# Rework of the opening and closing schedules of the two-attention-block kernel: head order, bank choice, early statistics for image 1, and a separate table for the last full round

A Trainium2 kernel in raw Bass, reviewed for correctness before it was run.

## The reference

~~~python
import numpy as np
import jax
import jax.numpy as jnp
def _softmax(x, axis=-1):
    return jax.nn.softmax(x, axis=axis)
def _gelu(x):
    return jax.nn.gelu(x, approximate=True)
def _silu(x):
    return jax.nn.silu(x)
def _sigmoid(x):
    return jax.nn.sigmoid(x)
def _layernorm(x, axis=-1, eps=1e-05):
    m = jnp.mean(x, axis=axis, keepdims=True)
    v = jnp.var(x, axis=axis, keepdims=True)
    return (x - m) / jnp.sqrt(v + eps)
def _scatter_add(tgt, idx, src, axis=0):
    return tgt.at[idx].add(src)
def _segment_sum(src, seg, n):
    return jax.ops.segment_sum(src, seg, n)
kernel_name = 'mk_conv_seq_d2_conv_nchw256_r2_d65dff'
def setup_inputs(seed: int=0):
    np.random.seed(seed)
    _w = jnp.asarray
    def _rec_inputs():
        import jax
        import jax.numpy as jnp
        _gk = jax.random.key(seed)
        x = -0.0002928 + 1 * jax.random.normal(jax.random.fold_in(_gk, 1), (16, 128, 32, 32), jnp.float32)
        return x
    x = _rec_inputs()
    def _L0_conv_setup():
        import jax, jax.numpy as jnp
        import numpy as np
        from math import sqrt
        DIM = 128
        HEADS = 4
        GROUPS = min(DIM // 4, 32)
        EPS = 1e-06
        def _group_norm(x, scale, bias):
            B, C, H, W = x.shape
            xg = x.reshape(B, GROUPS, C // GROUPS, H, W)
            mean = xg.mean(axis=(2, 3, 4), keepdims=True)
            var = xg.var(axis=(2, 3, 4), keepdims=True)
            xg = (xg - mean) * jax.lax.rsqrt(var + EPS)
            x = xg.reshape(B, C, H, W)
            return x * scale[None, :, None, None] + bias[None, :, None, None]
        def _lin_ch(x, W, b):
            return jnp.einsum('bchw,cd->bdhw', x, W) + b[None, :, None, None]
        key = jax.random.key(seed)
        ks = jax.random.split(key, 10)
        B, C, H, W = (16, DIM, 32, 32)
        x = jax.random.normal(ks[0], (B, C, H, W), dtype=jnp.float32)
        s = 1.0 / sqrt(C)
        inp = {'x': x, 'gn_scale': jnp.ones((C,), jnp.float32), 'gn_bias': jnp.zeros((C,), jnp.float32), 'Wq': jax.random.normal(ks[1], (C, C), jnp.float32) * s, 'bq': jnp.zeros((C,), jnp.float32), 'Wk': jax.random.normal(ks[2], (C, C), jnp.float32) * s, 'bk': jnp.zeros((C,), jnp.float32), 'Wv': jax.random.normal(ks[3], (C, C), jnp.float32) * s, 'bv': jnp.zeros((C,), jnp.float32), 'Wp': jax.random.normal(ks[4], (C, C), jnp.float32) * s, 'bp': jnp.zeros((C,), jnp.float32)}
        return inp
    _L0_conv_all = _L0_conv_setup()
    _L0_conv_in = {k: v for k, v in _L0_conv_all.items() if k in ('gn_scale', 'gn_bias', 'Wq', 'bq', 'Wk', 'bk', 'Wv', 'bv', 'Wp', 'bp')}
    del _L0_conv_all
    def _L1_conv_setup():
        import jax, jax.numpy as jnp
        import numpy as np
        NUM_GROUPS = 8
        EPS = 1e-05
        def _group_norm(x, w, b):
            B, C, H, W = x.shape
            g = NUM_GROUPS
            xg = x.reshape(B, g, C // g, H, W)
            mean = jnp.mean(xg, axis=(2, 3, 4), keepdims=True)
            var = jnp.var(xg, axis=(2, 3, 4), keepdims=True)
            xn = (xg - mean) * jax.lax.rsqrt(var + EPS)
            xn = xn.reshape(B, C, H, W)
            return xn * w[None, :, None, None] + b[None, :, None, None]
        key = jax.random.key(seed)
        ks = jax.random.split(key, 4)
        B, C, H, W = (4, 128, 32, 32)
        x = jax.random.normal(ks[0], (B, C, H, W), dtype=jnp.float32)
        gn_w = jnp.ones((C,), dtype=jnp.float32)
        gn_b = jnp.zeros((C,), dtype=jnp.float32)
        qkv_w = jax.random.normal(ks[1], (3 * C, C), dtype=jnp.float32) * (1.0 / np.sqrt(C))
        qkv_b = jnp.zeros((3 * C,), dtype=jnp.float32)
        proj_w = jax.random.normal(ks[2], (C, C), dtype=jnp.float32) * (1.0 / np.sqrt(C))
        proj_b = jnp.zeros((C,), dtype=jnp.float32)
        return {'x': x, 'gn_w': gn_w, 'gn_b': gn_b, 'qkv_w': qkv_w, 'qkv_b': qkv_b, 'proj_w': proj_w, 'proj_b': proj_b}
    _L1_conv_all = _L1_conv_setup()
    _L1_conv_in = {k: v for k, v in _L1_conv_all.items() if k in ('gn_w', 'gn_b', 'qkv_w', 'qkv_b', 'proj_w', 'proj_b')}
    del _L1_conv_all
    return {'x': x, 'L0_conv_gn_scale': _L0_conv_in['gn_scale'], 'L0_conv_gn_bias': _L0_conv_in['gn_bias'], 'L0_conv_Wq': _L0_conv_in['Wq'], 'L0_conv_bq': _L0_conv_in['bq'], 'L0_conv_Wk': _L0_conv_in['Wk'], 'L0_conv_bk': _L0_conv_in['bk'], 'L0_conv_Wv': _L0_conv_in['Wv'], 'L0_conv_bv': _L0_conv_in['bv'], 'L0_conv_Wp': _L0_conv_in['Wp'], 'L0_conv_bp': _L0_conv_in['bp'], 'L1_conv_gn_w': _L1_conv_in['gn_w'], 'L1_conv_gn_b': _L1_conv_in['gn_b'], 'L1_conv_qkv_w': _L1_conv_in['qkv_w'], 'L1_conv_qkv_b': _L1_conv_in['qkv_b'], 'L1_conv_proj_w': _L1_conv_in['proj_w'], 'L1_conv_proj_b': _L1_conv_in['proj_b']}
def reference(x, L0_conv_gn_scale, L0_conv_gn_bias, L0_conv_Wq, L0_conv_bq, L0_conv_Wk, L0_conv_bk, L0_conv_Wv, L0_conv_bv, L0_conv_Wp, L0_conv_bp, L1_conv_gn_w, L1_conv_gn_b, L1_conv_qkv_w, L1_conv_qkv_b, L1_conv_proj_w, L1_conv_proj_b):
    import jax
    import jax.numpy as jnp
    def _L0_conv_ref(x, gn_scale, gn_bias, Wq, bq, Wk, bk, Wv, bv, Wp, bp):
        import jax, jax.numpy as jnp
        import numpy as np
        from math import sqrt
        DIM = 128
        HEADS = 4
        GROUPS = min(DIM // 4, 32)
        EPS = 1e-06
        def _group_norm(x, scale, bias):
            B, C, H, W = x.shape
            xg = x.reshape(B, GROUPS, C // GROUPS, H, W)
            mean = xg.mean(axis=(2, 3, 4), keepdims=True)
            var = xg.var(axis=(2, 3, 4), keepdims=True)
            xg = (xg - mean) * jax.lax.rsqrt(var + EPS)
            x = xg.reshape(B, C, H, W)
            return x * scale[None, :, None, None] + bias[None, :, None, None]
        def _lin_ch(x, W, b):
            return jnp.einsum('bchw,cd->bdhw', x, W) + b[None, :, None, None]
        B, C, H, W = x.shape
        dh = C // HEADS
        _x = _group_norm(x, gn_scale, gn_bias)
        q = _lin_ch(_x, Wq, bq).reshape(B, HEADS, dh, H, W)
        k = _lin_ch(_x, Wk, bk).reshape(B, HEADS, dh, H, W)
        v = _lin_ch(_x, Wv, bv).reshape(B, HEADS, dh, H, W)
        scores = jnp.einsum('bhdxy,bhdij->bhxyij', q, k) / sqrt(C)
        scores = scores.reshape(B, HEADS, H, W, H * W)
        weights = jax.nn.softmax(scores, axis=-1).reshape(B, HEADS, H, W, H, W)
        h = jnp.einsum('bhxyij,bhdij->bhdxy', weights, v).reshape(B, C, H, W)
        h = _lin_ch(h, Wp, bp)
        ret = (x + h) / sqrt(2.0)
        return ret
    def _L1_conv_ref(x, gn_w, gn_b, qkv_w, qkv_b, proj_w, proj_b):
        import jax, jax.numpy as jnp
        import numpy as np
        NUM_GROUPS = 8
        EPS = 1e-05
        def _group_norm(x, w, b):
            B, C, H, W = x.shape
            g = NUM_GROUPS
            xg = x.reshape(B, g, C // g, H, W)
            mean = jnp.mean(xg, axis=(2, 3, 4), keepdims=True)
            var = jnp.var(xg, axis=(2, 3, 4), keepdims=True)
            xn = (xg - mean) * jax.lax.rsqrt(var + EPS)
            xn = xn.reshape(B, C, H, W)
            return xn * w[None, :, None, None] + b[None, :, None, None]
        B, C, H, W = x.shape
        N = H * W
        h = _group_norm(x, gn_w, gn_b)
        h_flat = h.reshape(B, C, N).transpose(0, 2, 1)
        qkv = jnp.einsum('bnc,oc->bno', h_flat, qkv_w) + qkv_b
        q, k, v = jnp.split(qkv, 3, axis=-1)
        scale = 1.0 / jnp.sqrt(jnp.asarray(C, dtype=x.dtype))
        scores = jnp.einsum('bnc,bmc->bnm', q, k) * scale
        attn = jax.nn.softmax(scores, axis=-1)
        out = jnp.einsum('bnm,bmc->bnc', attn, v)
        out = jnp.einsum('bnc,oc->bno', out, proj_w) + proj_b
        out = out.transpose(0, 2, 1).reshape(B, C, H, W)
        return out + x
    def _gn(v, G=32, eps=1e-05):
        B_, C_, H_, W_ = v.shape
        g = v.reshape(B_, G, C_ // G, H_, W_)
        m = jnp.mean(g, axis=(2, 3, 4), keepdims=True)
        s = jnp.var(g, axis=(2, 3, 4), keepdims=True)
        return ((g - m) / jnp.sqrt(s + eps)).reshape(v.shape)
    def _ln_c(v, eps=1e-06):
        m = jnp.mean(v, axis=1, keepdims=True)
        s = jnp.var(v, axis=1, keepdims=True)
        return (v - m) / jnp.sqrt(s + eps)
    def _ln_t(v, eps=1e-05):
        m = jnp.mean(v, axis=-1, keepdims=True)
        s = jnp.var(v, axis=-1, keepdims=True)
        return (v - m) / jnp.sqrt(s + eps)
    def _to_tokens(v):
        B_, C_, H_, W_ = v.shape
        return v.reshape(B_, C_, H_ * W_).transpose(0, 2, 1)
    def _from_tokens(t, like):
        B_, C_, H_, W_ = like.shape
        return t.transpose(0, 2, 1).reshape(B_, C_, H_, W_)
    x = _L0_conv_ref(x, L0_conv_gn_scale, L0_conv_gn_bias, L0_conv_Wq, L0_conv_bq, L0_conv_Wk, L0_conv_bk, L0_conv_Wv, L0_conv_bv, L0_conv_Wp, L0_conv_bp)
    x = _L1_conv_ref(x, L1_conv_gn_w, L1_conv_gn_b, L1_conv_qkv_w, L1_conv_qkv_b, L1_conv_proj_w, L1_conv_proj_b)
    return x
_drawn_inputs = setup_inputs
def setup_inputs(seed=0):
    import zlib
    import numpy as np
    out = dict(_drawn_inputs(seed))
    spreads = {'L0_conv_gn_scale': (1.0, 0.6),
     'L0_conv_gn_bias': (0.0, 0.1),
     'L0_conv_bq': (0.0, 0.8),
     'L0_conv_bk': (0.0, 0.8),
     'L0_conv_bv': (0.0, 0.1),
     'L0_conv_bp': (0.0, 0.1),
     'L1_conv_gn_w': (1.0, 0.2),
     'L1_conv_gn_b': (0.0, 0.1),
     'L1_conv_qkv_b': (0.0, 0.1),
     'L1_conv_proj_b': (0.0, 0.1)}
    factors = {}
    for name, (base, spread) in spreads.items():
        noise = np.random.default_rng([zlib.crc32(name.encode()), seed]).standard_normal(out[name].shape)
        drawn = base * np.exp(spread * noise) if base else spread * noise
        out[name] = jnp.asarray(drawn.astype(out[name].dtype))
    for name, factor in factors.items():
        out[name] = (out[name] * factor).astype(out[name].dtype)
    return out
~~~

## The kernel before

This version passed the check below.

Parts that the change does not touch are left out, as marked.

~~~python
from contextlib import ExitStack
import math
import concourse.bass as bass
from concourse import mybir
F32 = mybir.dt.float32
F32R = mybir.dt.float32r
ALU = mybir.AluOpType
ACT = mybir.ActivationFunctionType
AX = mybir.AxisListType
C = 128
N = 1024
HALF = 512
KT = N // C
HEADS = 4
DH = C // HEADS
SPLIT = 3 * DH
STEPS = 2 * KT
NVEC = 12
RING = 4
SCALE = 1.0 / math.sqrt(C)
EPS = (1e-6, 1e-5)
WQ, WK, WV, WP = range(4)
GAMMA, BETA, BQ, BK, BV, BP = range(6)
GAPS = 4 * STEPS
MAXES = 2 * KT * HEADS
FIRST = MAXES // 2
def folded(pieces):
    out = []
    for name, arg, offset, *at in pieces:
        for back in range(4):
            here = [g - GAPS * back if g is not None and g // GAPS == back else None for g in at]
            if any(g is not None for g in here):
                out.append((name, arg, offset - back, *here))
    return out
TILE_GAPS, TILE_FIRST = 8, 41
def tile_pieces(t, first):
    return [("score1", (t, 0), 0, first, None, None),
            ("score1", (t, 1), 0, first + 1, None, None),
            ("max1", t, 0, None, None, first + 1),
            ("exp1", t, 0, None, first + 1, None),
            ("rinv", t, 0, None, None, first + 3),
            ("turn", t, 0, first + 3, first + 3, None),
            ("pv1a", t, 0, first + 5, first + 6, None),
            ("pv1b", t, 0, first + 6, None, None)]
BLOCK1 = [(p[0], p[1], -1) + p[3:] for t in range(KT) for p in tile_pieces(t, TILE_FIRST + TILE_GAPS * t)] + [
    ("out", 0, -1, GAPS + 13, None, GAPS + 13), ("out", 1, -1, GAPS + 42, None, GAPS + 43),
]
VALUES = [("pv", n, 0, 8 * n + 11, None, None) for n in range(STEPS // 2)]
MAX_EARLY = (
# ... lines 50 to 52 left out
MAX_LATE = (
# ... lines 54 to 56 left out
MAX_AT = sorted([(g, 0) for g in MAX_EARLY] + [(g, 1) for g in MAX_LATE])
EARLY_MAX = [("max", n, 1, g, None, g) for n, (g, late) in enumerate(MAX_AT) if not late]
LATE_MAX = [("max", n, 1, g, None, g) for n, (g, late) in enumerate(MAX_AT) if late]
SHIFTS = [
    ("gather", 0, 1, None, None, 55), ("shift", 0, 1, 58, None, 58), ("gather", 1, 1, None, None, GAPS + 24),
    ("shift", 1, 1, GAPS + 28, None, GAPS + 28),
]
NEXT0 = [
    ("stats0", 0, 2, None, None, 40), ("mean0", 0, 2, 46, None, 46), ("var0", 0, 2, 49, None, 49),
    ("affine0", 0, 2, None, None, 61), ("norm0", 0, 2, None, GAPS + 1, None),
    ("q0", 0, 2, GAPS + 5, GAPS + 5, GAPS + 5), ("q0", 1, 2, GAPS + 5, GAPS + 5, GAPS + 5),
    ("k0", 0, 2, GAPS + 6, GAPS + 6, GAPS + 8), ("k0", 1, 2, GAPS + 7, GAPS + 7, GAPS + 8),
    ("v0", 0, 2, GAPS + 11, GAPS + 11, None), ("v0", 1, 2, GAPS + 20, GAPS + 20, None),
]
CHAIN = [
    ("save", 0, 0, None, 34, None), ("sums", 0, 0, 45, 45, None), ("recip", (0, 0), 0, None, None, 49),
    ("recip", (0, 1), 0, None, None, 52), ("recip", (0, 2), 0, None, None, 54), ("recip", (0, 3), 0, None, None, 57),
    ("proj", 0, 0, 61, None, 61), ("stats1", 0, 0, None, None, 62), ("save", 1, 0, None, GAPS + 2, None),
    ("sums", 1, 0, GAPS + 7, GAPS + 7, None), ("recip", (1, 0), 0, None, None, GAPS + 10),
    ("recip", (1, 1), 0, None, None, GAPS + 11), ("recip", (1, 2), 0, None, None, GAPS + 15),
    ("recip", (1, 3), 0, None, None, GAPS + 15), ("proj", 1, 0, GAPS + 19, None, GAPS + 19),
    ("stats1", 1, 0, None, None, GAPS + 20), ("mean1", 0, 0, GAPS + 22, None, GAPS + 22),
    ("var1", 0, 0, GAPS + 23, None, GAPS + 24), ("affine1", 0, 0, None, None, GAPS + 27),
    ("norm1", 0, 0, None, GAPS + 31, None), ("q1", 0, 0, GAPS + 36, GAPS + 36, GAPS + 37),
    ("q1", 1, 0, GAPS + 36, GAPS + 36, GAPS + 37), ("k1", 0, 0, GAPS + 38, GAPS + 38, GAPS + 39),
    ("k1", 1, 0, GAPS + 38, GAPS + 38, GAPS + 39), ("v1", 0, 0, GAPS + 40, GAPS + 40, None),
    ("v1", 1, 0, GAPS + 41, GAPS + 41, None),
]
ROUND = folded(EARLY_MAX + BLOCK1 + VALUES + CHAIN + NEXT0 + SHIFTS + LATE_MAX)
ADD_THEN = {
    2: (("scale", 1, -1),), 4: (("form", 0, 0),), 6: (("rstd", 1, -1),), 20: (("rstd", 0, 2), ("scale", 0, 0),),
}
HEAD = [
    ("norm0", 0, 0, None, 4, None),
    ("q0", 0, 0, 5, 5, 6), ("q0", 1, 0, 5, 5, 6), ("k0", 0, 0, 7, 7, 8), ("k0", 1, 0, 7, 7, 8),
    ("v0", 0, 0, 9, 9, None), ("v0", 1, 0, 9, 9, None),
] + [("max", n, 0, 10 + n, None, 10 + n) for n in range(FIRST)] + [
    ("stats0", 0, 1, None, None, 20), ("mean0", 0, 1, 24, None, 24), ("var0", 0, 1, 28, None, 28),
    ("affine0", 0, 1, None, None, 10 + FIRST),
    ("gather", 0, 0, None, None, 10 + FIRST), ("shift", 0, 0, 11 + FIRST, None, 11 + FIRST)]
HEAD_GAPS = 12 + FIRST
FIRST_MAX = [g for g in (*range(4), *range(10, 22)) for _ in range(2)]
ROUND_FIRST = [p for p in ROUND if p[0] not in ("max", "gather", "shift") or p[2]] + [
    ("max", FIRST + n, 0, g, None, g) for n, g in enumerate(FIRST_MAX)] + [
    ("gather", 1, 0, None, None, 22), ("shift", 1, 0, 23, None, 23)]
DIRECT = 2
LAST_TILE, LAST_FIRST, LAST_SPACE = 3, 3, 4
def last_tile_pieces(t, offset, first):
    return [("score1", (t, 0), offset, first, None, None), ("score1", (t, 1), offset, first, None, None),
            ("max1", t, offset, None, None, first), ("exp1", t, offset, None, first + 1, None),
            ("rinv", t, offset, None, None, first + 2), ("turn", t, offset, first + 5, first + 5, None),
            ("pv1a", t, offset, first + 10, first + 10, None), ("pv1b", t, offset, first + 10, None, None)]
def tile_of(piece):
    return piece[1][0] if piece[0] == "score1" else piece[1]
LAST_TILES = [(t, -2) for t in range(LAST_TILE, KT)] + [(t, -1) for t in range(KT)]
LAST_AT = {tile: LAST_FIRST + LAST_SPACE * n for n, tile in enumerate(LAST_TILES)}
LAST_BLOCK1 = [p for tile in LAST_TILES for p in last_tile_pieces(*tile, LAST_AT[tile])]
ROUND_LAST = [p for p in folded(BLOCK1) if p[2] == -2 and p[0] != "out" and tile_of(p) < LAST_TILE
              ] + [p for p in folded(VALUES) if p[2] == -1] + LAST_BLOCK1 + [
    ("out", 0, -2, LAST_AT[3, -2] + 11, None, LAST_AT[3, -2] + 11),
    ("out", 1, -2, LAST_AT[KT - 1, -2] + 11, None, LAST_AT[KT - 1, -2] + 11),
    ("out", 0, -1, LAST_AT[3, -1] + 11, None, LAST_AT[3, -1] + 11),
    ("out", 1, -1, LAST_AT[KT - 1, -1] + 11, None, LAST_AT[KT - 1, -1] + 11),
    ("save", 1, -1, None, 4, None), ("sums", 1, -1, 4, 4, None), ("recip", (1, 0), -1, None, None, 5),
    ("recip", (1, 1), -1, None, None, 5), ("recip", (1, 2), -1, None, None, 5), ("recip", (1, 3), -1, None, None, 5),
    ("proj", 1, -1, 9, None, 9), ("stats1", 1, -1, None, None, 9),
    ("mean1", 0, -1, 11, None, 11), ("var1", 0, -1, 12, None, 12), ("affine1", 0, -1, None, None, 14),
    ("norm1", 0, -1, None, 14, None),
    ("q1", 0, -1, 20, 20, 20), ("q1", 1, -1, 20, 20, 20), ("k1", 0, -1, 21, 21, 21), ("k1", 1, -1, 21, 21, 21),
    ("v1", 0, -1, 30, 30, None), ("v1", 1, -1, 30, 30, None),
]
LAST_GAPS = LAST_AT[KT - 1, -1] + 12
PE, SC, VE = 3, 4, 5
BANKED = {"max": VE, "q0": VE, "k0": VE, "q1": VE, "k1": VE, "v0": SC, "v1": SC, "mean0": VE, "var0": VE, "mean1": VE,
          "var1": VE, "shift": VE, "sums": SC, "proj": VE, "out": VE}
IN_ACC = ("q0", "k0", "q1", "k1")
def rounds_of(images):
    return [("head", 0, HEAD_GAPS)] + [("round", i, GAPS if i < images else LAST_GAPS) for i in range(images + 1)]
def pieces_of(kind, i, engine, gap, images):
    table = HEAD if kind == "head" else ROUND_FIRST if i == 0 else ROUND_LAST if i == images else ROUND
    return [(p[0], p[1], i + p[2]) for p in table if p[engine] == gap and 0 <= i + p[2] < images]
def all_pieces(engine, images):
    out, before = [], 0
    for kind, i, gaps in rounds_of(images):
        out += [(piece, before + gap) for gap in range(gaps) for piece in pieces_of(kind, i, engine, gap, images)]
        before += gaps
    return out
def head_maximum(piece):
    return piece[0] == "max" and piece[2] == 0 and piece[1] < FIRST
BANKS = 5
FIRST_PIECES = [(("mean0", 0, 0), -1), (("var0", 0, 0), -1)]
def bank_uses(images):
    back = {VE: dict(all_pieces(VE, images)), SC: dict(all_pieces(SC, images))}
    uses, counts, last, free = {}, [[0, 0] for _ in range(BANKS)], [None] * BANKS, [(-1, 0)] * BANKS
    for piece, _ in FIRST_PIECES + all_pieces(PE, images):
        if piece[0] in BANKED:
            shared = (0, 1, 3, 4) if head_maximum(piece) else (0, 1)
            b = 2 if piece[0] in IN_ACC and piece[1] == 0 else min(shared, key=lambda n: free[n])
            uses[piece] = (b, sum(counts[b]), counts[b][0], counts[b][1], last[b])
            last[b] = BANKED[piece[0]]
            free[b] = (back[last[b]].get(piece, -1), len(uses))
            counts[b][0 if last[b] == VE else 1] += 1
    return uses
def bass_two_attention_blocks(nc, x, weights, vectors, constants, out):
    images = x.shape[0]
    x_dram = x.rearrange("b c h w -> b c (h w)")
    out_dram = out.rearrange("b c h w -> b c (h w)")
    uses = bank_uses(images)
    TWO_SETS = KT * (images - 2) + LAST_TILE
    def bank_of(piece):
        return uses[piece][0]
    def filled(piece):
        return uses[piece][1] + 1
    def given_back(piece):
        return uses[piece][2 if BANKED[piece[0]] == VE else 3] + 1
    def tile_set(j, t):
        return (t - LAST_TILE) % 2 if KT * j + t >= TWO_SETS else 0
    def tiles_before(j, t):
        T = KT * j + t
# ... lines 176 to 180 left out
    with ExitStack() as ctx:
        def sb(name, shape, dt=F32):
            return ctx.enter_context(nc.sbuf_tensor(name, shape, dt))
        def ps(name, shape, dt=F32):
            return ctx.enter_context(nc.psum_tensor(name, shape, dt))
        def sem(name):
            return ctx.enter_context(nc.semaphore(name))
# ... lines 188 to 197 left out
        minus_half = sb("minus_half", [C, 1])
        xin = sb("xin", [C, N])
        x1 = sb("x1", [C, 3, N])
        xh = sb("xh", [C, N])
        part = [sb(n, [C, N], F32R) for n in ("q_hi", "q_lo", "k_hi", "k_lo")]
        part1 = [sb(n, [C, N], F32R) for n in ("q1_hi", "q1_lo", "k1_hi", "k1_lo")]
        qs = sb("q_stack", [C, 3, HEADS, HALF], F32R)
        ks = sb("k_stack", [C, 2, HEADS, N], F32R)
        v0 = sb("v0", [C, 2, KT, C])
        v1 = sb("v1", [C, KT, C])
        probs = sb("probs", [C, RING, HEADS, HALF])
        sum0 = sb("sum0", [C, 2, HEADS, HALF])
# ... lines 210 to 223 left out
        DIFF, NEGMEAN, VARIN, VAREPS, RSTD, GAIN, OFFSET = range(7)
        parts_dram = nc.dram_tensor("parts_dram", (4, C, N), F32).ap()
# ... lines 226 to 232 left out
        prep_pool = sem("prep_pool")
        xin_loaded = sem("xin_loaded")
        x1_loaded = sem("x1_loaded")
        x1_formed = sem("x1_formed")
        bank_full = [sem(f"bank_full{b}") for b in range(BANKS)]
        bank_free = [{VE: sem(f"bank_free_ve{b}"), SC: sem(f"bank_free_sc{b}")} for b in range(BANKS)]
        gn_step = [sem(f"gn_step{b}") for b in range(2)]
        GN_STEPS = 5
# ... lines 241 to 247 left out
        STACK_DMAS = 3
# ... lines 249 to 254 left out
        ADDS = 2 * (KT - 1)
# ... lines 256 to 267 left out
        PREP_PE, PREP_VE = 4, 9
# ... lines 269 to 273 left out
        def max_of(n):
            return n // FIRST * 4 + n // 4 % 4, n // 16 % 2, n % 4
        def halves(h):
            return slice(HALF * h, HALF * (h + 1))
        def tile(t):
            return slice(C * t, C * (t + 1))
        def head(h):
            return slice(DH * h, DH * (h + 1))
        def score_bank(i, index):
# ... lines 283 to 285 left out
        def score1_pair(j, t):
            return scores[:, 0:2, :].rearrange("p b n -> p (b n)") if tile_set(j, t) else scores1[:, :]
        def out1(j, t):
            return scores[:, 2, 0:C] if KT * j + t >= TWO_SETS else scores1[:, 0:C]
        def probs1_of(j, t):
            return probs[:, 0, 0:2, :].rearrange("p h n -> p (h n)") if tile_set(j, t) else probs1[:, :]
        def turned_of(j, t):
            return probs[:, 0, 2:4, :].rearrange("p h n -> p (h n)") if tile_set(j, t) else turned[:, :]
        def has0(i):
            return 0 <= i < images
        block = ctx.enter_context(nc.Block())
        @block.sync
        def _(sp):
            sp.dma_start(xin[:, :], x_dram[0]).then_inc(xin_loaded, 16)
            sp.dma_start(wts[:, :, :], weights).then_inc(const_loaded, 16)
            def load_x(i):
                sp.wait_ge(norm_done[0], i)
                sp.dma_start(xin[:, :], x_dram[i]).then_inc(xin_loaded, 16)
            def put_parts(i):
                for n, which in enumerate(("q0", "k0")):
                    sp.wait_ge(hi_done[0], 4 * i + 2 * n + 2)
                    sp.dma_start(parts_dram[2 * n], part[2 * n][:, :].bitcast(F32)).then_inc(parts_out[n], 16)
                    for piece in [(which, h, i) for h in range(2)]:
                        sp.wait_ge(bank_free[bank_of(piece)][VE], given_back(piece))
                    sp.dma_start(parts_dram[2 * n + 1], part[2 * n + 1][:, :].bitcast(F32)).then_inc(parts_out[n], 16)
            def stack_queries(i, half):
                sp.wait_ge(parts_out[0], 32 * (i + 1))
                if 2 * i + half >= 3:
                    sp.wait_ge(score_full, 4 * KT * (2 * i + half - 2) + (half == 0))
                for group, k in enumerate((0, 1, 0)):
                    sp.dma_start(qs[DH * group:DH * (group + 1), q_half(i, half), :, :].bitcast(F32),
                                 parts_dram[k][:, halves(half)].rearrange("(h r) n -> r h n", h=HEADS)).then_inc(
                                     stacked_q[half], 16)
            def stack_keys(i, half):
                sp.wait_ge(parts_out[1], 32 * (i + 1))
                for group, k in enumerate((2, 2, 3)):
                    sp.dma_start(ks[DH * group:DH * (group + 1), i % 2, :, halves(half)].bitcast(F32),
                                 parts_dram[k][:, halves(half)].rearrange("(h r) n -> r h n", h=HEADS)).then_inc(
                                     stacked_k[half], 16)
            def load_shift(i, half):
                piece = ("shift", half, i)
                sp.wait_ge(bank_free[bank_of(piece)][VE], given_back(piece))
                sp.dma_start(qs[SPLIT:SPLIT + 1, q_half(i, half), :, :].rearrange(
                    "p h (t n) -> p (h t) n", n=C).bitcast(F32), neg[:, :].bitcast(F32)).then_inc(shift_loaded, 16)
            def store(i, half):
                piece = ("out", half, i)
                sp.wait_ge(bank_free[bank_of(piece)][VE], given_back(piece))
                sp.dma_start(out_dram[i][:, halves(half)], x1[:, i % 3, halves(half)]).then_inc(stored, 16)
            load_x(1)
            put_parts(0)
            stack_queries(0, 0)
            stack_keys(0, 0)
            stack_keys(0, 1)
            stack_queries(0, 1)
            for i in range(3):
                sp.dma_start(x1[:, i, :], x_dram[i]).then_inc(x1_loaded, 16)
            load_shift(0, 0)
            for i in range(images):
                if has0(i + 2):
                    load_x(i + 2)
                if has0(i + 1):
                    put_parts(i + 1)
                    stack_queries(i + 1, 0)
                    stack_keys(i + 1, 0)
                    stack_keys(i + 1, 1)
                if i >= 2:
                    store(i - 2, 0)
                load_shift(i, 1)
                if has0(i + 1):
                    stack_queries(i + 1, 1)
                if i >= 2:
                    store(i - 2, 1)
                if i >= 2 and has0(i + 1):
                    sp.wait_ge(stored, 32 * (i - 1))
                    sp.dma_start(x1[:, (i + 1) % 3, :], x_dram[i + 1]).then_inc(x1_loaded, 16)
                if has0(i + 1):
                    load_shift(i + 1, 0)
            for i in range(images - 2, images):
                for half in range(2):
                    store(i, half)
            sp.wait_ge(stored, 32 * images)
        @block.gpsimd
        def _(pool):
            pool.memset(ones[:, :], 1.0).then_inc(prep_pool, 1)
            pool.wait_ge(prep_pool, 1)
            pool.memset(minus_half[:, :], -0.5).then_inc(prep_pool, 1)
            pool.wait_ge(prep_pool, 2)
            def rstd(b, i):
                piece = (f"var{b}", 0, i)
                pool.wait_ge(bank_free[bank_of(piece)][VE], given_back(piece))
                pool.tensor_tensor(gn[b][:, RSTD:RSTD + 1], gn[b][:, VAREPS:VAREPS + 1], minus_half[:, :],
                                   ALU.pow).then_inc(rstd_done[b], 1)
            def form_x1(i):
                pool.wait_ge(x1_loaded, 16 * (i + 1))
                pool.tensor_scalar(x1[:, i % 3, :], x1[:, i % 3, :], math.sqrt(0.5), proj_bias[:, 0:1], ALU.mult,
                                   ALU.add).then_inc(x1_formed, 1)
            def scale(half, i):
                pool.wait_ge(recip_done, 4 * (2 * i + half + 1))
                pool.wait_ge(saved, 2 * i + half + 1)
                pool.tensor_tensor(mix[:, halves(half)], mix[:, halves(half)], rb[:, halves(half)],
                                   ALU.mult).then_inc(scaled, 1)
            def add(i, half, kt, two):
                pool.wait_ge(exp_done, 4 * (STEPS * i + KT * half + kt) + 2 * two + 2)
                total = sum0[:, half, 2 * two:2 * two + 2, :]
                if kt == 1:
                    pool.wait_ge(pv_done, STEPS * i + KT * half + 1)
                else:
                    pool.wait_ge(added[two], block_of(i, half, kt))
                pool.tensor_tensor(total, total, probs[:, ring_slot(i, half, kt), 2 * two:2 * two + 2, :],
                                   ALU.add).then_inc(added[two], 1)
            rstd(0, 0)
            pool.wait_ge(rstd_done[0], 1)
            pool.memset(ks[SPLIT:C, :, :, :].bitcast(F32), 1.0).then_inc(prep_pool, 1)
            pool.wait_ge(prep_pool, 3)
            rstd(0, 1)
            pool.wait_ge(prep_ve, PREP_VE)
            for i in range(images):
                for n in range(2 * ADDS - (2 * DIRECT if i == images - 1 else 0)):
                    half, kt, two = n // ADDS, n // 2 % (KT - 1) + 1, n % 2
                    add(i, half, kt, two)
                    for piece, arg, offset in ADD_THEN.get(n, ()):
                        if has0(i + offset):
                            if piece == "form":
                                form_x1(i + offset)
                            elif piece == "scale":
                                scale(arg, i + offset)
                            else:
                                rstd(arg, i + offset)
            scale(1, images - 1)
            rstd(1, images - 1)
        @block.scalar
        def _(act):
            def exp(i, index):
                n, h = divmod(index, 4)
                half, kt = divmod(n, KT)
                if h == 0 and kt == 0:
                    if i:
                        piece = ("sums", half, i - 1)
                        act.wait_ge(bank_full[bank_of(piece)], filled(piece))
                elif h == 0 and block_of(i, half, kt) >= RING:
                    before = block_of(i, half, kt) - RING
                    bi, rest = divmod(before, 2 * (KT - 1))
# ... lines 428 to 432 left out
                act.activation(dst, score_bank(i, index), ACT.Exp).then_inc(exp_done, 1)
            def save(i, half):
                act.wait_ge(pv_done, STEPS * i + KT * (half + 1))
                if i:
                    piece = ("proj", half, i - 1)
                    act.wait_ge(bank_full[bank_of(piece)], filled(piece))
                act.copy(mix[:, halves(half)], acc[:, :]).then_inc(saved, 1)
            def exp1(j, t):
                act.wait_ge(negmax_done, KT * j + t + 1)
                if KT * j + t:
# ... lines 443 to 445 left out
            def evict(j, t):
                act.wait_ge(turned_full, KT * j + t + 1)
                if KT * j + t:
                    act.wait_ge(pv1_done, tiles_before(j, t))
                act.copy(turned_of(j, t), score1_pair(j, t)).then_inc(evicted, 1)
            def oevict(j, t):
                act.wait_ge(pv1_done, KT * j + t + 1)
                act.wait_ge(rinv_done, KT * j + t + 1)
                if j:
                    before = ("out", t // 4, j - 1)
                    act.wait_ge(bank_full[bank_of(before)], filled(before))
                act.activation(mixed1[:, t, :], out1(j, t), ACT.Identity,
                               scale=rowinv[:, t:t + 1]).then_inc(oevicted, 1)
            def norm(b, i):
                act.wait_ge(affine_done[b], i + 1)
                before = ("v1", 1, i - 3) if b == 0 else ("v0", 1, min(i + 2, images - 1))
                if before[2] >= 0:
                    act.wait_ge(bank_full[bank_of(before)], filled(before))
                elif i:
                    before = ("v0", 1, i - 1)
                    act.wait_ge(bank_full[bank_of(before)], filled(before))
                src = xin[:, :] if b == 0 else x1[:, i % 3, :]
                act.activation(xh[:, :], src, ACT.Identity, bias=gn[b][:, OFFSET:OFFSET + 1],
                               scale=gn[b][:, GAIN:GAIN + 1]).then_inc(norm_done[b], 1)
            def high(b, which, half, i):
                piece = ("qk"[which] + str(b), half, i)
                p = bank_of(piece)
                act.wait_ge(bank_full[p], filled(piece))
                if (which, half) == (0, 0) and i and b == 0:
                    if i == 1:
                        act.wait_ge(rowmax_done, 1)
                    for stacked in (*stacked_q, *stacked_k):
                        act.wait_ge(stacked, 16 * STACK_DMAS * i)
                elif (which, half) == (0, 0) and i:
                    act.wait_ge(score1_full, 2 * KT * i)
                bias = bq_scaled[:, b:b + 1] if which == 0 else vec(b, BK)
                act.activation((part, part1)[b][2 * which][:, halves(half)], banks[p][:, :], ACT.Identity,
                               bias=bias).then_inc(hi_done[b], 1)
            def value(b, half, i):
                piece = (f"v{b}", half, i)
                p = bank_of(piece)
                act.wait_ge(bank_full[p], filled(piece))
                if b == 0 and half == 0 and i >= 2:
                    act.wait_ge(pv_done, STEPS * (i - 1))
                if b == 1 and half == 0 and i:
                    act.wait_ge(pv1_done, KT * i)
                dst = v0[:, i % 2, :, :] if b == 0 else v1[:, :, :]
                act.copy(dst[:, 4 * half:4 * half + 4, :].rearrange("p t n -> p (t n)"),
                         banks[p][:, :]).then_inc(bank_free[p][SC], 1)
            def row_sums(i, half):
                piece = ("sums", half, i)
                p = bank_of(piece)
                act.wait_ge(bank_full[p], filled(piece))
# ... lines 499 to 505 left out
            act.wait_ge(prep_ve, PREP_VE)
            for kind, i, gaps in rounds_of(images):
                for gap in range(gaps):
                    if kind == "round" and has0(i):
                        exp(i, gap)
                    for name, arg, img in pieces_of(kind, i, SC, gap, images):
                        if name == "turn":
                            evict(img, arg)
                        elif name == "pv1a":
                            oevict(img, arg)
                        elif name == "exp1":
                            exp1(img, arg)
                        elif name == "save":
                            save(img, arg)
                        elif name in ("norm0", "norm1"):
                            norm(int(name[-1]), img)
                        elif name in ("q0", "q1", "k0", "k1"):
                            high(int(name[-1]), "qk".index(name[0]), arg, img)
                        elif name in ("v0", "v1"):
                            value(int(name[-1]), arg, img)
                        elif name == "sums":
                            row_sums(img, arg)
        @block.vector
        def _(dve):
            def col(b, n):
                return gn[b][:, n:n + 1]
            def half_stats(b, half, i):
                if b == 1:
                    piece = ("proj", half, i)
                    dve.wait_ge(bank_free[bank_of(piece)][VE], given_back(piece))
                elif half == 0:
                    dve.wait_ge(xin_loaded, 16 * (i + 1))
                src = xin[:, :] if b == 0 else x1[:, i % 3, :]
                dve.bn_stats(stats[b][:, half, :], src[:, halves(half)]).then_inc(gn_step[b], 1)
                if half:
                    dve.wait_ge(gn_step[b], GN_STEPS * i + 2)
                    dve.bn_aggr(mv[b][:, :], stats[b][:, :, :]).then_inc(gn_step[b], 1)
            def group_mean(b, i):
                piece = (f"mean{b}", 0, i)
                p = bank_of(piece)
                dve.wait_ge(bank_full[p], filled(piece))
                dve.tensor_tensor(col(b, DIFF), mv[b][:, 0:1], banks[p][:, 0:1], ALU.subtract)
                dve.tensor_scalar(col(b, NEGMEAN), banks[p][:, 0:1], -1.0, None,
                                  ALU.mult).then_inc(bank_free[p][VE], 1)
                dve.wait_ge(bank_free[p][VE], given_back(piece))
                dve.tensor_scalar(col(b, VARIN), col(b, DIFF), col(b, DIFF), mv[b][:, 1:2], ALU.mult,
                                  ALU.add).then_inc(gn_step[b], 1)
            def group_var(b, i):
# ... lines 554 to 573 left out
            def maximum(n, i):
                piece = ("max", n, i)
                p = bank_of(piece)
                t, half, h = max_of(n)
                dve.wait_ge(bank_full[p], filled(piece))
                dve.tensor_reduce(halfmax[:, h, t, half:half + 1], banks[p][:, :], AX.X,
                                  ALU.max).then_inc(bank_free[p][VE], 1)
            def gather(half, i):
                for n in range(2):
                    piece = ("max", FIRST * (half + 1) - 1 - n, i)
                    dve.wait_ge(bank_free[bank_of(piece)][VE], given_back(piece))
                tiles = slice(KT // 2 * half, KT // 2 * (half + 1))
                dve.tensor_reduce(rowmax[:, half, :].rearrange("p (h t) -> p h t", h=HEADS),
                                  halfmax[:, :, tiles, :], AX.X, ALU.max).then_inc(rowmax_done, 1)
            def shift(half, i):
                piece = ("shift", half, i)
                p = bank_of(piece)
                dve.wait_ge(bank_full[p], filled(piece))
                if 2 * i + half:
                    dve.wait_ge(shift_loaded, 16 * (2 * i + half))
                dve.tensor_scalar(neg[:, :], banks[p][0:HEADS * KT // 2, 0:C], -1.0, None,
                                  ALU.mult).then_inc(bank_free[p][VE], 1)
            def recip(half, quarter, i):
                if quarter == 0:
                    piece = ("sums", half, i)
                    dve.wait_ge(bank_free[bank_of(piece)][SC], given_back(piece))
                cut = rb[:, HALF * half + C * quarter:HALF * half + C * (quarter + 1)]
                dve.reciprocal(cut, cut).then_inc(recip_done, 1)
            def residual(half, i):
                piece = ("proj", half, i)
                p = bank_of(piece)
                dve.wait_ge(bank_full[p], filled(piece))
                dve.wait_ge(x1_formed, i + 1)
                res = x1[:, i % 3, halves(half)]
                dve.tensor_tensor(res, banks[p][:, :], res, ALU.add).then_inc(bank_free[p][VE], 1)
            def max1(j, t):
                dve.wait_ge(score1_full, 2 * (KT * j + t + 1))
                dve.tensor_reduce(negmax[:, t:t + 1], score1_pair(j, t), AX.X, ALU.max,
                                  negate=True).then_inc(negmax_done, 1)
            def rinv(j, t):
                dve.wait_ge(exp1_done, KT * j + t + 1)
                dve.reciprocal(rowinv[:, t:t + 1], rowsum[:, t:t + 1]).then_inc(rinv_done, 1)
            def output(half, j):
                piece = ("out", half, j)
                p = bank_of(piece)
                dve.wait_ge(bank_full[p], filled(piece))
                res = x1[:, j % 3, halves(half)]
                dve.scalar_tensor_tensor(out=res, in0=banks[p][:, :], scalar=proj_bias[:, 1:2], in1=res,
                                         op0=ALU.add, op1=ALU.add).then_inc(bank_free[p][VE], 1)
# ... lines 623 to 638 left out
            dve.tensor_copy(wv_proj[:, :], scores1[:, HALF:HALF + C]).then_inc(prep_ve, 1)
            for kind, i, gaps in rounds_of(images):
                for gap in range(gaps):
                    for name, arg, img in pieces_of(kind, i, VE, gap, images):
                        if name == "max":
                            maximum(arg, img)
                        elif name == "stats0":
                            half_stats(0, 0, img)
                            half_stats(0, 1, img)
                        elif name == "stats1":
                            half_stats(1, arg, img)
                        elif name in ("mean0", "mean1"):
                            group_mean(int(name[-1]), img)
                        elif name in ("var0", "var1"):
                            group_var(int(name[-1]), img)
                        elif name in ("affine0", "affine1"):
                            affine(int(name[-1]), img)
                        elif name in ("q0", "q1", "k0", "k1"):
                            low(int(name[-1]), "qk".index(name[0]), arg, img)
                        elif name == "gather":
# ... lines 659 to 672 left out
        def _(pe):
            def score(i, index):
# ... lines 675 to 685 left out
                pe.matmul(score_bank(i, index), ks[0:SPLIT + 1, i % 2, h, tile(kt)],
                          qs[0:SPLIT + 1, q_half(i, half), h, :], start=True, stop=True).then_inc(score_full, 1)
            def pv(i, n):
                half, kt = divmod(n, KT)
                if n == 0:
# ... lines 691 to 704 left out
            def score1(j, t, half):
                if t == 0 and half == 0:
                    for piece in [(which, h, j) for which in ("q1", "k1") for h in range(2)]:
                        pe.wait_ge(bank_free[bank_of(piece)][VE], given_back(piece))
                    if j == 0:
                        for n in range(FIRST):
                            pe.wait_ge(bank_free[bank_of(("max", n, 0))][VE], given_back(("max", n, 0)))
                T = KT * j + t
                if half == 0 and T == TWO_SETS + 1:
# ... lines 714 to 720 left out
                pe.matmul(dst, q_lo[:, tile(t)], k_hi[:, halves(half)], start=False,
                          stop=True).then_inc(score1_full, 1)
            def turn(j, t):
                pe.wait_ge(exp1_done, KT * j + t + 1)
                for kt in range(KT):
# ... lines 726 to 740 left out
            def work(piece):
# ... lines 742 to 745 left out
                if p == 2 and (name == "q1" or i):
                    pe.wait_ge(saved, 2 * (i - 1) if name[-1] == "0" else min(2 * i + 3, 2 * images))
                dst = banks[p]
                b = int(name[-1]) if name[-1] in "01" else 0
                if name == "max":
# ... lines 751 to 760 left out
                    if arg % FIRST == 0:
                        pe.wait_ge(stacked_q[arg // FIRST], 16 * STACK_DMAS * (i + 1))
                    if arg in (0, FIRST // 2) or (arg, i) == (FIRST, 0):
                        pe.wait_ge(stacked_k[half], 16 * STACK_DMAS * (i + 1))
# ... lines 765 to 826 left out
def kernel(**inputs):
# ... lines 828 to 846 left out
    args = [nc.dram_tensor(n, v.shape, mybir.dt.from_np(v.dtype), kind="ExternalInput").ap() for n, v in arrays.items()]
    out = nc.dram_tensor("out_0_dram", a["x"].shape, F32, kind="ExternalOutput").ap()
# ... lines 849 to 851 left out
~~~

## The change

The change shortens the start and the end of the pipeline. Image 1's group-norm statistics move to the start of the head and read an early copy of the image in `x1` slot 1. The first image's projections may also use the idle `scores1` banks, and its value projections move in among the maxima. The last full round gets its own table, `ROUND_END`, which finishes block 1 of image 13 and starts two tiles of image 14.

~~~diff
--- before.py
+++ after.py
@@ -86,22 +86,35 @@
 ADD_THEN = {
     2: (("scale", 1, -1),), 4: (("form", 0, 0),), 6: (("rstd", 1, -1),), 20: (("rstd", 0, 2), ("scale", 0, 0),),
 }
 HEAD = [
-    ("norm0", 0, 0, None, 4, None),
-    ("q0", 0, 0, 5, 5, 6), ("q0", 1, 0, 5, 5, 6), ("k0", 0, 0, 7, 7, 8), ("k0", 1, 0, 7, 7, 8),
-    ("v0", 0, 0, 9, 9, None), ("v0", 1, 0, 9, 9, None),
+    ("norm0", 0, 0, None, 0, None), ("stats0", 0, 1, None, None, 0),
+    ("q0", 0, 0, 1, 1, 1), ("k0", 0, 0, 2, 2, 2), ("mean0", 0, 1, 3, None, 3), ("k0", 1, 0, 4, 4, 4),
+    ("q0", 1, 0, 5, 5, 5), ("var0", 0, 1, 6, None, 6),
 ] + [("max", n, 0, 10 + n, None, 10 + n) for n in range(FIRST)] + [
-    ("stats0", 0, 1, None, None, 20), ("mean0", 0, 1, 24, None, 24), ("var0", 0, 1, 28, None, 28),
-    ("affine0", 0, 1, None, None, 10 + FIRST),
+    ("v0", 0, 0, 18, 18, None), ("v0", 1, 0, 19, 19, None), ("affine0", 0, 1, None, None, 20),
     ("gather", 0, 0, None, None, 10 + FIRST), ("shift", 0, 0, 11 + FIRST, None, 11 + FIRST)]
 HEAD_GAPS = 12 + FIRST
-FIRST_MAX = [g for g in (*range(4), *range(10, 22)) for _ in range(2)]
-ROUND_FIRST = [p for p in ROUND if p[0] not in ("max", "gather", "shift") or p[2]] + [
+FIRST_MAX = [*range(4), *(g for g in range(10, 24) for _ in range(2))]
+ROUND_FIRST = [p for p in ROUND if (p[0] not in ("max", "gather", "shift") or p[2]) and p[:3] != ("pv", 0, 0)] + [
+    ("pv", 0, 0, 8, None, None)] + [
     ("max", FIRST + n, 0, g, None, g) for n, g in enumerate(FIRST_MAX)] + [
-    ("gather", 1, 0, None, None, 22), ("shift", 1, 0, 23, None, 23)]
+    ("gather", 1, 0, None, None, 24), ("shift", 1, 0, 25, None, 25)]
+END_AT = {(KT - 5 + n, -2): g for n, g in enumerate((1, 9, 18, 27, 36))}
+END_AT.update({(0, -1): 46, (1, -1): 55})
+def end_tile_pieces(t, offset, first):
+    return [("score1", (t, 0), offset, first, None, None), ("score1", (t, 1), offset, first + 1, None, None),
+            ("max1", t, offset, None, None, first + 1), ("exp1", t, offset, None, first + 1, None),
+            ("rinv", t, offset, None, None, first + 3), ("turn", t, offset, first + 4, first + 4, None),
+            ("pv1a", t, offset, first + 7, first + 8, None), ("pv1b", t, offset, first + 8, None, None)]
+TILE_PIECES = ("score1", "max1", "exp1", "rinv", "turn", "pv1a", "pv1b")
+END_PIECES = [("out", 1, -2, 45, None, 45), ("pv", 0, 0, 8, None, None)] + [
+    (name, arg, -1, g, g, g) for name, arg, g in (("q1", 0, 38), ("q1", 1, 38), ("k1", 0, 40), ("k1", 1, 40))] + [
+    ("v1", 0, -1, 45, 45, None), ("v1", 1, -1, 45, 45, None)]
+ROUND_END = [p for p in ROUND if p[0] not in TILE_PIECES and p[:3] not in [q[:3] for q in END_PIECES]] + [
+    p for (t, offset), first in END_AT.items() for p in end_tile_pieces(t, offset, first)] + END_PIECES
 DIRECT = 2
-LAST_TILE, LAST_FIRST, LAST_SPACE = 3, 3, 4
+LAST_TILE, LAST_FIRST, LAST_SPACE = 2, 3, 4
 def last_tile_pieces(t, offset, first):
     return [("score1", (t, 0), offset, first, None, None), ("score1", (t, 1), offset, first, None, None),
             ("max1", t, offset, None, None, first), ("exp1", t, offset, None, first + 1, None),
             ("rinv", t, offset, None, None, first + 2), ("turn", t, offset, first + 5, first + 5, None),
@@ -110,21 +123,22 @@
     return piece[1][0] if piece[0] == "score1" else piece[1]
 LAST_TILES = [(t, -2) for t in range(LAST_TILE, KT)] + [(t, -1) for t in range(KT)]
 LAST_AT = {tile: LAST_FIRST + LAST_SPACE * n for n, tile in enumerate(LAST_TILES)}
 LAST_BLOCK1 = [p for tile in LAST_TILES for p in last_tile_pieces(*tile, LAST_AT[tile])]
-ROUND_LAST = [p for p in folded(BLOCK1) if p[2] == -2 and p[0] != "out" and tile_of(p) < LAST_TILE
-              ] + [p for p in folded(VALUES) if p[2] == -1] + LAST_BLOCK1 + [
+LAST_CHAIN = [
+    ("save", 1, -1, None, 4, None), ("sums", 1, -1, 4, 4, None), ("recip", (1, 0), -1, None, None, 5),
+    ("recip", (1, 1), -1, None, None, 5), ("recip", (1, 2), -1, None, None, 8), ("recip", (1, 3), -1, None, None, 8),
+    ("proj", 1, -1, 14, None, 14), ("stats1", 1, -1, None, None, 14),
+    ("mean1", 0, -1, 16, None, 15), ("var1", 0, -1, 17, None, 16), ("affine1", 0, -1, None, None, 17),
+    ("norm1", 0, -1, None, 18, None),
+    ("q1", 0, -1, 22, 22, 22), ("q1", 1, -1, 22, 22, 22), ("k1", 0, -1, 24, 24, 24), ("k1", 1, -1, 24, 24, 24),
+    ("v1", 0, -1, 34, 34, None), ("v1", 1, -1, 34, 34, None),
+]
+ROUND_LAST = [p for p in folded(VALUES) if p[2] == -1] + LAST_CHAIN + LAST_BLOCK1 + [
     ("out", 0, -2, LAST_AT[3, -2] + 11, None, LAST_AT[3, -2] + 11),
     ("out", 1, -2, LAST_AT[KT - 1, -2] + 11, None, LAST_AT[KT - 1, -2] + 11),
     ("out", 0, -1, LAST_AT[3, -1] + 11, None, LAST_AT[3, -1] + 11),
     ("out", 1, -1, LAST_AT[KT - 1, -1] + 11, None, LAST_AT[KT - 1, -1] + 11),
-    ("save", 1, -1, None, 4, None), ("sums", 1, -1, 4, 4, None), ("recip", (1, 0), -1, None, None, 5),
-    ("recip", (1, 1), -1, None, None, 5), ("recip", (1, 2), -1, None, None, 5), ("recip", (1, 3), -1, None, None, 5),
-    ("proj", 1, -1, 9, None, 9), ("stats1", 1, -1, None, None, 9),
-    ("mean1", 0, -1, 11, None, 11), ("var1", 0, -1, 12, None, 12), ("affine1", 0, -1, None, None, 14),
-    ("norm1", 0, -1, None, 14, None),
-    ("q1", 0, -1, 20, 20, 20), ("q1", 1, -1, 20, 20, 20), ("k1", 0, -1, 21, 21, 21), ("k1", 1, -1, 21, 21, 21),
-    ("v1", 0, -1, 30, 30, None), ("v1", 1, -1, 30, 30, None),
 ]
 LAST_GAPS = LAST_AT[KT - 1, -1] + 12
 PE, SC, VE = 3, 4, 5
 BANKED = {"max": VE, "q0": VE, "k0": VE, "q1": VE, "k1": VE, "v0": SC, "v1": SC, "mean0": VE, "var0": VE, "mean1": VE,
@@ -132,16 +146,19 @@
 IN_ACC = ("q0", "k0", "q1", "k1")
 def rounds_of(images):
     return [("head", 0, HEAD_GAPS)] + [("round", i, GAPS if i < images else LAST_GAPS) for i in range(images + 1)]
 def pieces_of(kind, i, engine, gap, images):
-    table = HEAD if kind == "head" else ROUND_FIRST if i == 0 else ROUND_LAST if i == images else ROUND
+    table = (HEAD if kind == "head" else ROUND_FIRST if i == 0 else ROUND_END if i == images - 1
+             else ROUND_LAST if i == images else ROUND)
     return [(p[0], p[1], i + p[2]) for p in table if p[engine] == gap and 0 <= i + p[2] < images]
 def all_pieces(engine, images):
     out, before = [], 0
     for kind, i, gaps in rounds_of(images):
         out += [(piece, before + gap) for gap in range(gaps) for piece in pieces_of(kind, i, engine, gap, images)]
         before += gaps
     return out
+def in_head(piece):
+    return head_maximum(piece) or (piece[2] == 0 and piece[0] in ("q0", "k0", "v0"))
 def head_maximum(piece):
     return piece[0] == "max" and piece[2] == 0 and piece[1] < FIRST
 BANKS = 5
 FIRST_PIECES = [(("mean0", 0, 0), -1), (("var0", 0, 0), -1)]
@@ -149,10 +166,11 @@
     back = {VE: dict(all_pieces(VE, images)), SC: dict(all_pieces(SC, images))}
     uses, counts, last, free = {}, [[0, 0] for _ in range(BANKS)], [None] * BANKS, [(-1, 0)] * BANKS
     for piece, _ in FIRST_PIECES + all_pieces(PE, images):
         if piece[0] in BANKED:
-            shared = (0, 1, 3, 4) if head_maximum(piece) else (0, 1)
-            b = 2 if piece[0] in IN_ACC and piece[1] == 0 else min(shared, key=lambda n: free[n])
+            shared = (0, 1, 3, 4) if in_head(piece) else (0, 1)
+            in_acc = piece[0] in IN_ACC and piece[1] == 0 and piece != ("k0", 0, 0)
+            b = 2 if in_acc else min(shared, key=lambda n: free[n])
             uses[piece] = (b, sum(counts[b]), counts[b][0], counts[b][1], last[b])
             last[b] = BANKED[piece[0]]
             free[b] = (back[last[b]].get(piece, -1), len(uses))
             counts[b][0 if last[b] == VE else 1] += 1
@@ -297,8 +315,9 @@
         @block.sync
         def _(sp):
             sp.dma_start(xin[:, :], x_dram[0]).then_inc(xin_loaded, 16)
             sp.dma_start(wts[:, :, :], weights).then_inc(const_loaded, 16)
+            sp.dma_start(x1[:, 1, :], x_dram[1]).then_inc(x1_loaded, 16)
             def load_x(i):
                 sp.wait_ge(norm_done[0], i)
                 sp.dma_start(xin[:, :], x_dram[i]).then_inc(xin_loaded, 16)
             def put_parts(i):
@@ -336,11 +355,11 @@
             stack_queries(0, 0)
             stack_keys(0, 0)
             stack_keys(0, 1)
             stack_queries(0, 1)
-            for i in range(3):
+            load_shift(0, 0)
+            for i in (0, 2):
                 sp.dma_start(x1[:, i, :], x_dram[i]).then_inc(x1_loaded, 16)
-            load_shift(0, 0)
             for i in range(images):
                 if has0(i + 2):
                     load_x(i + 2)
                 if has0(i + 1):
@@ -375,9 +394,9 @@
                 pool.wait_ge(bank_free[bank_of(piece)][VE], given_back(piece))
                 pool.tensor_tensor(gn[b][:, RSTD:RSTD + 1], gn[b][:, VAREPS:VAREPS + 1], minus_half[:, :],
                                    ALU.pow).then_inc(rstd_done[b], 1)
             def form_x1(i):
-                pool.wait_ge(x1_loaded, 16 * (i + 1))
+                pool.wait_ge(x1_loaded, 16 * max(i + 1, 3))
                 pool.tensor_scalar(x1[:, i % 3, :], x1[:, i % 3, :], math.sqrt(0.5), proj_bias[:, 0:1], ALU.mult,
                                    ALU.add).then_inc(x1_formed, 1)
             def scale(half, i):
                 pool.wait_ge(recip_done, 4 * (2 * i + half + 1))
@@ -457,8 +476,10 @@
                 act.activation(mixed1[:, t, :], out1(j, t), ACT.Identity,
                                scale=rowinv[:, t:t + 1]).then_inc(oevicted, 1)
             def norm(b, i):
                 act.wait_ge(affine_done[b], i + 1)
+                if b == 0 and i == 1:
+                    act.wait_ge(xin_loaded, 16 * (i + 1))
                 before = ("v1", 1, i - 3) if b == 0 else ("v0", 1, min(i + 2, images - 1))
                 if before[2] >= 0:
                     act.wait_ge(bank_full[bank_of(before)], filled(before))
                 elif i:
@@ -533,10 +554,10 @@
                 if b == 1:
                     piece = ("proj", half, i)
                     dve.wait_ge(bank_free[bank_of(piece)][VE], given_back(piece))
                 elif half == 0:
-                    dve.wait_ge(xin_loaded, 16 * (i + 1))
-                src = xin[:, :] if b == 0 else x1[:, i % 3, :]
+                    dve.wait_ge(x1_loaded if i == 1 else xin_loaded, 16 if i == 1 else 16 * (i + 1))
+                src = x1[:, i % 3, :] if b or i == 1 else xin[:, :]
                 dve.bn_stats(stats[b][:, half, :], src[:, halves(half)]).then_inc(gn_step[b], 1)
                 if half:
                     dve.wait_ge(gn_step[b], GN_STEPS * i + 2)
                     dve.bn_aggr(mv[b][:, :], stats[b][:, :, :]).then_inc(gn_step[b], 1)
~~~

## The check

The check is the build for the chip, then a run in the instruction-level simulator with its race detector on. The run must end, and the outputs must be finite and agree with the reference within bounds. The ways it can end:

A. it passes
B. a data race: two accesses to the same memory (SBUF, PSUM or DRAM) that nothing orders, a PSUM bank conflict among them
C. a semaphore race: a wait that different increments can meet, or an increment or clear that is not ordered with a wait and can change what the wait sees
D. deadlock or hang: instructions wait on each other for ever, whether the build finds the cycle, the simulator stops, or the run times out
E. NaN or inf turns up in an output or on the way
F. wrong values: finite, but they differ from the reference by more than the check allows
G. a read of memory that was never written or still holds another tile's data, or an access out of bounds
H. the build refuses the kernel: no space, an operand or instruction that the hardware rules do not allow, or a check of the builder such as low-precision accumulation
I. the chip stops the program with an error

## The review, before the run

**Least trusted: `hi_done` against the new head order.** `high` ends in `.then_inc(hi_done[b], 1)`, so the semaphore counts pieces in the order ACT runs them and does not name them. SP reads it in `put_parts`: `sp.wait_ge(hi_done[0], 4 * i + 2 * n + 2)`, then sends all of `part[2 * n][:, :]` to `parts_dram[2 * n]`. For i = 0, n = 0 the threshold is 2, meant as "both halves of q0".

- Old HEAD on ACT: q0(0), q0(1) at gap 5, then k0(0), k0(1) at gap 7. Count 2 meant that q was complete.
- New HEAD on ACT: q0(0) at gap 1, k0(0) at gap 2, k0(1) at gap 4, q0(1) at gap 5. Count 2 now means q0(0) and k0(0). `q_hi[:, 512:1024]` is written only at count 4.

Nothing else holds that DMA. `load_x(1)` before it waits for `norm_done`, which precedes every projection. The `bank_free` waits for both halves stand after the high-part DMA and guard only the low part. The DMA's read of `q_hi` half 1 is therefore unordered with ACT's write of it.

PE still has mean0(1), k0(1) and q0(1) to run after k0(0). The DMA probably reads bytes never written, so NaN could follow through `parts_dram[0]` into `qs`. The unordered pair exists whatever the timing. The k0 threshold of 4 is still right, and later images keep q0, q0, k0, k0, so only image 0 is affected.

**`x1_loaded`.** The early load of slot 1 is the only source of the first 16. The loads of slots 0 and 2 now follow `load_shift(0, 0)`, which waits for the VE shift, itself after `stats0(1)`. The wait of 16 has one meaning. `form_x1` waits for `16 * max(i + 1, 3)`, which is 48 for images 0 to 2. Safe.

**`x1` slot 1.** VE reads it for statistics and Pool rewrites it in `form_x1(1)`. Pool's `rstd(0, 1)` waits for var0(1), which follows `bn_aggr` and its wait for both `bn_stats`. Ordered.

**`xin`.** The statistics no longer cover `norm0(1)`. The added `act.wait_ge(xin_loaded, 16 * (i + 1))` gives 32, and `load_x(2)` waits for `norm_done` 2. Safe.

**Head banks.** Working `bank_uses` by hand:

| piece | bank |
|---|---|
| q0(0) | 2 |
| k0(0) | 3 |
| mean0(1) | 0 |
| k0(1) | 4 |
| q0(1) | 1 |
| var0(1) | 0 |

VE and PE take them in the same order, so no cycle appears. Banks 3 and 4 held prep data, but `norm0(0)` comes after ACT's `prep_ve` wait and q0(0) needs its output. v0 is followed by further maxima, and `score1` waits for every head maximum.

**First round.** `FIRST_MAX` has 4 + 28 = 32 entries, as FIRST requires. The gather at 24 and shift at 25 follow the last maximum at 23. pv at PE gap 8 needs the exps of ACT gaps 0 to 7, which is feasible.

**End rounds.** Round 14 covers tiles 0 to 2 of image 13. `END_AT` covers tiles 3 to 7, then tiles 0 and 1 of image 14. `LAST_TILE` = 2 continues from there with no gap or repeat. `TWO_SETS` becomes 8·14 + 2 = 114 and the sets still alternate.

q1(15) on ACT gap 22 waits for 240 `score1_full`, reached at PE gap 23, and PE does not need that ACT step first. The tightest spot is PE gap 9 of `ROUND_END`, where the next score1 needs an eviction from ACT gap 9. That holds if scores run ahead of exps.

**Numerics, shapes, operand rules.** No arithmetic, dtype or tile shape changes.

Chances: A 4%, B 76%, C 1%, D 4%, E 7%, F 2%, G 5%, H 0.5%, I 0.5%.

Forecast: B.

## The result

The version read memory that it had not written, or went out of bounds.

~~~text
RuntimeError: Attempt to read data for sbuf tensor q_hi (id: 20) accessed memory that's partially uninitialized
~~~

## The repair

A later version passed the same check. Against the failing version:

~~~diff
--- before.py
+++ after.py
@@ -303,32 +303,35 @@
             return (2 * i + half) % 3
         def score1_pair(j, t):
             return scores[:, 0:2, :].rearrange("p b n -> p (b n)") if tile_set(j, t) else scores1[:, :]
         def out1(j, t):
             return scores[:, 2, 0:C] if KT * j + t >= TWO_SETS else scores1[:, 0:C]
         def probs1_of(j, t):
             return probs[:, 0, 0:2, :].rearrange("p h n -> p (h n)") if tile_set(j, t) else probs1[:, :]
         def turned_of(j, t):
             return probs[:, 0, 2:4, :].rearrange("p h n -> p (h n)") if tile_set(j, t) else turned[:, :]
+        def hi_count(b, which, half, i):
+            order = ((0, 0), (1, 0), (1, 1), (0, 1)) if (b, i) == (0, 0) else ((0, 0), (0, 1), (1, 0), (1, 1))
+            return 4 * i + order.index((which, half)) + 1
         def has0(i):
             return 0 <= i < images
         block = ctx.enter_context(nc.Block())
         @block.sync
         def _(sp):
             sp.dma_start(xin[:, :], x_dram[0]).then_inc(xin_loaded, 16)
             sp.dma_start(wts[:, :, :], weights).then_inc(const_loaded, 16)
             sp.dma_start(x1[:, 1, :], x_dram[1]).then_inc(x1_loaded, 16)
             def load_x(i):
                 sp.wait_ge(norm_done[0], i)
                 sp.dma_start(xin[:, :], x_dram[i]).then_inc(xin_loaded, 16)
             def put_parts(i):
                 for n, which in enumerate(("q0", "k0")):
-                    sp.wait_ge(hi_done[0], 4 * i + 2 * n + 2)
+                    sp.wait_ge(hi_done[0], max(hi_count(0, n, half, i) for half in range(2)))
                     sp.dma_start(parts_dram[2 * n], part[2 * n][:, :].bitcast(F32)).then_inc(parts_out[n], 16)
                     for piece in [(which, h, i) for h in range(2)]:
                         sp.wait_ge(bank_free[bank_of(piece)][VE], given_back(piece))
                     sp.dma_start(parts_dram[2 * n + 1], part[2 * n + 1][:, :].bitcast(F32)).then_inc(parts_out[n], 16)
             def stack_queries(i, half):
                 sp.wait_ge(parts_out[0], 32 * (i + 1))
                 if 2 * i + half >= 3:
                     sp.wait_ge(score_full, 4 * KT * (2 * i + half - 2) + (half == 0))
                 for group, k in enumerate((0, 1, 0)):
@@ -581,19 +584,19 @@
                 dve.wait_ge(rstd_done[b], i + 1)
                 dve.tensor_scalar(col(b, GAIN), col(b, RSTD), vec(b, GAMMA), None, ALU.mult).then_inc(gn_step[b], 1)
                 dve.wait_ge(gn_step[b], GN_STEPS * (i + 1))
                 dve.tensor_scalar(col(b, OFFSET), col(b, NEGMEAN), col(b, GAIN), vec(b, BETA), ALU.mult,
                                   ALU.add).then_inc(affine_done[b], 1)
             def low(b, which, half, i):
                 piece = ("qk"[which] + str(b), half, i)
                 p = bank_of(piece)
                 hi, lo = (part, part1)[b][2 * which:2 * which + 2]
-                dve.wait_ge(hi_done[b], 4 * i + 2 * which + half + 1)
+                dve.wait_ge(hi_done[b], hi_count(b, which, half, i))
                 bias = bq_scaled[:, b:b + 1] if which == 0 else vec(b, BK)
                 dve.scalar_tensor_tensor(out=lo[:, halves(half)], in0=banks[p][:, :], scalar=bias,
                                          in1=hi[:, halves(half)].bitcast(F32), op0=ALU.add,
                                          op1=ALU.subtract).then_inc(bank_free[p][VE], 1)
             def maximum(n, i):
                 piece = ("max", n, i)
                 p = bank_of(piece)
                 t, half, h = max_of(n)
                 dve.wait_ge(bank_full[p], filled(piece))
~~~

## Which parts matter

Each of these was run through the same check:

- only the part of the repair at lines 312 to 312 (from `def has0(i):`) of the failing version: read memory that it had not written, or went out of bounds, as before
- the repair without its part at lines 325 to 325 (from `sp.wait_ge(hi_done[0], 4 * i + 2 * n + 2)`) of the failing version: read memory that it had not written, or went out of bounds, as before
- the repair without its part at lines 590 to 590 (from `dve.wait_ge(hi_done[b], 4 * i + 2 * which + half + 1)`) of the failing version: passed the check

## Why

**The cause.** ACT raises `hi_done` in `high` with `.then_inc(hi_done[b], 1)`. The value is a count of finished pieces and says nothing about which pieces they were. SP gives the count a meaning in `put_parts`:

`sp.wait_ge(hi_done[0], 4 * i + 2 * n + 2)`

For image 0 and n = 0 the threshold is 2, read as "both halves of q0 are written". SP then starts a DMA whose source is the whole of `part[2 * n][:, :]`, which is the tensor `q_hi`, all 1024 columns.

The change reordered HEAD and left that line alone. ACT's order for the first image is this.

| count after the piece | old HEAD | new HEAD |
|---|---|---|
| 1 | q0(0) | q0(0) |
| 2 | q0(1) | k0(0) |
| 3 | k0(0) | k0(1) |
| 4 | k0(1) | q0(1) |

**How the message comes about.** SP reaches `put_parts(0)` after `load_x(1)`, which waits only for the first `norm_done`. That event precedes every projection. SP then passes at count 2, after q0(0) and k0(0). Columns 512 to 1023 of `q_hi` get their first write only at count 4. Between those two counts ACT still has to run k0(1) and q0(1), each after its matmul on PE.

The DMA therefore finds half of its source written and half never written. That matches "sbuf tensor q_hi" and "partially uninitialized". The `bank_free` waits in the same function stand after this DMA and guard only the `q_lo` transfer.

**What repairs it.** The new wait is `max(hi_count(0, n, half, i) for half in range(2))`. `hi_count` holds ACT's real order for image 0.

- For image 0 and n = 0 it gives max(1, 4) = 4, so q0(1) is finished before the read.
- For image 0 and n = 1 it gives max(2, 3) = 3, and SP has already seen 4.
- For later images it gives 4i + 2 and 4i + 4, the old numbers, which suit the unchanged order q0, q0, k0, k0.

This cures the fault, because the read now follows the write through a semaphore value that implies it. The runs agree. Without the change at line 325 the failure stays, and the `hi_count` definition alone changes nothing. The definition together with line 325 passes.

**What is not needed.** The change in `low` at line 590 is not needed to pass. The old formula there, for image 0, asks 1 for q0(0), 3 for k0(0), 4 for k0(1) and 2 for q0(1). The first is exact and the next two wait longer than they must. The value 2 for q0(1) is too small taken alone. VE runs q0(1) last, at gap 5, after its own wait for 4 at gap 4, so the data is ready. The repaired form is exact and no longer leans on that order.

**What the evidence does not settle.** The tool stopped at the unwritten read. Whether the race detector would have reported the same pair of accesses on its own is not shown (not run).

## On a chip

By the code the missing order is there on a chip too; whether unwritten bytes are sent depends on timing, and no chip run is shown. The Trainium skill's page "DMA: Bandwidth & Descriptors" states that semaphore waits happen on the issuing sequencer and not in the DMA engines, so once SP passes at 2 nothing holds the transfer. Whatever bytes lay in the second half of `q_hi` could go through `parts_dram[0]` into `qs` by `stack_queries(0, 1)`, giving wrong attention for half the queries of image 0 with no error from the code.

## The review in hindsight

The review found the cause exactly: the threshold 2 in `put_parts`, the new ACT order, and `q_hi[:, 512:1024]` written only at count 4. The deciding step was listing which piece brings `hi_done` to each value, in the old and the new HEAD.

It chose another letter, B at 76% with G at 5%. It wrote "The DMA probably reads bytes never written, so NaN could follow" and then argued "The unordered pair exists whatever the timing". That treated the unwritten read as something that would flow on as NaN, and assumed that the race report would come first.

Its own facts pointed to G. This is image 0, so no earlier image has filled `q_hi`. The late half is a first write. ACT has to finish k0(1) and then run q0(1) between the release of the wait and the end of that write, so an early read was likely. The same missing order on a later image would have found old, written data.

The review did not examine `low`, whose wait `4 * i + 2 * which + half + 1` rests on the same order. That formula turned out harmless, by VE's order of pieces.

## What to carry to other kernels

When a schedule table is reordered, list every semaphore that counts several kinds of piece, and recompute for each wait which pieces the count then stands for. A threshold can stay reachable and still mean different data. To judge how a missing order may show first, ask among other things whether the bytes concerned were ever written before: here the late write was the first of columns 512 to 1023, and the tool reported an uninitialised read rather than a race. A too-small wait can be covered by an earlier, larger wait on the same engine, as `low` was here, so check each consumer separately.
